# Sparse gated MLP plus layer-normed shared and routed experts, with residual

A Trainium2 kernel in raw Bass, and a series of changes to it. Each change is traced through the code, then its result is given.

The kernel runs four blocks of 512 tokens, and each block walks 212 weight granules through a ring of four slots. SP loads a granule into `raw`, ScalarE or Pool writes a rounded `hi` into `w[0]`, Pool writes the remainder `lo` into `w[1]`, and TensorE forms three matmuls per product into eight PSUM banks. While later granules run, VectorE and ScalarE search the bits of a per-token threshold that keeps half of the gate magnitudes, and the masked products are transposed for the last projection. Several SBUF tensors share bytes in `regions`. Counting semaphores order the engines: `lo_ready`, `granule_used`, `bank_filled` and `bank_emptied` for ring and banks, and further ones for each shared buffer.

## The inputs

The reference program's inputs, by name, type and shape:

~~~text
L0_attn_x: float32 [4, 512, 1024]
L0_attn_w_gate: float32 [2752, 1024]
L0_attn_w_up: float32 [2752, 1024]
L0_attn_w_down: float32 [1024, 2752]
L0_ffn_gate_w: float32 [1024, 8]
L0_ffn_up_w: float32 [1024, 2048]
L0_ffn_down_w: float32 [2048, 1024]
L0_ffn_fc1_w: float32 [1024, 512]
L0_ffn_fc2_w: float32 [512, 1024]
L0_ffn_expert_w: float32 [512, 512]
L0_ffn_ln_gamma: float32 [1024]
L0_ffn_ln_beta: float32 [1024]
~~~

## The kernel

This version passes the check below.

~~~python
from contextlib import ExitStack
import numpy as np
import concourse.bass as bass
from concourse import mybir
F32 = mybir.dt.float32
F32R = mybir.dt.float32r
I32 = mybir.dt.int32
U8 = mybir.dt.uint8
BF16 = mybir.dt.bfloat16
I16 = mybir.dt.int16
ALU = mybir.AluOpType
ACT = mybir.ActivationFunctionType
AX = mybir.AxisListType
P = 128
N = 512
TOKENS, HID = 2048, 1024
GATED, SHARED, LATENT, EXPERTS = 2752, 2048, 512, 8
KEPT = GATED - GATED // 2
EPS = 1e-5
TILES = N // P
BLOCKS = TOKENS // N
HK = HID // P
LK = LATENT // P
GK = -(-GATED // P)
LAST = GATED - (GK - 1) * P
PAD = P - LAST
GC = -(-GATED // N)
TAIL = GATED - (GC - 1) * N
SC = SHARED // N
RING = 4
BITS = 31
STEPS = [(("gate", c), HK) for c in range(GC)]
STEPS += [(("latent", 0), HK), (("hidden", 0), HK), (("hidden", 1), HK),
          (("routed", 0), LK), (("routed", 1), LK), (("shared", 0), HK), (("shared", 1), HK),
          (("hidden", 2), HK), (("hidden", 3), HK), (("shared", 2), HK), (("shared", 3), HK)]
STEPS += [(("up", c), HK) for c in range(GC - 1)]
STEPS += [(("out", 0), GK), (("out", 1), GK)]
START, END, SET = {}, {}, {}
_m = 0
for _s, (_name, _n) in enumerate(STEPS):
    START[_name], END[_name], SET[_name] = _m, _m + _n - 1, _s % 2
    _m += _n
GRANULES = _m
ENDS = sorted(END.values())
INNER = GRANULES - len(STEPS)
TURN_AFTER = [5, 9, 13, 17]
AHEAD = 4
TURN_LEAD = 5
FILLED, USE = {}, {}
USES = [0] * 8
def _fill(key, bank):
    FILLED[key] = len(FILLED)
    USE[key] = (bank, USES[bank])
    USES[bank] += 1
for _name, _n in STEPS[:-2]:
    if _name == ("up", GC - 2):
        for _c in range(AHEAD):
            _fill(("turn", 0, _c), _c)
    for _t in range(TILES):
        _fill((*_name, _t), 4 * SET[_name] + _t)
for _k in range(GK):
    if _k + AHEAD < GK:
        _fill(("turn", 0, _k + AHEAD), 4 + (_k + AHEAD) % 4)
for _t in range(TILES):
    _fill(("out", 0, _t), _t)
for _t in range(TILES):
    for _h in range(2):
        _fill(("token", _t, _h), 2 * (_t % 2) + _h)
for _t in range(TILES):
    _fill(("out", 1, _t), 4 + _t)
FILLS = len(FILLED)
FIRST = [("token", 0), ("token", 1), ("weights", 0), ("token", 2), ("token", 3), ("weights", 1)]
FIRST_AT, _m = {}, 0
for _key in FIRST:
    FIRST_AT[_key] = _m
    _m += 2 if _key[0] == "token" else LK
FIRST_FILLS = _m
FIRST_USES = [2, 2, 2, 2, 2, 2, 2, 2]
def filled(b, key):
    return FIRST_FILLS + b * FILLS + FILLED[key] + 1
def emptied(b, key):
    bank, use = USE[key]
    return bank, 1 + FIRST_USES[bank] + b * USES[bank] + use + 1
def released(b, m):
    return RING + b * INNER + sum(1 for x in range(m + 1) if x not in ENDS)
UP0, OUT0, OUT1 = START[("up", 0)], START[("out", 0)], START[("out", 1)]
HIGH_FROM = {"latent": 0, "hidden": LK, "turn": LK + SC * TILES, "token": LK + SC * TILES + GK}
HIGHS = LK + SC * TILES + GK + 2 * TILES
def highs(b, kind, n):
    return 2 * TILES + b * HIGHS + HIGH_FROM[kind] + n
READ_AT = {END[name] + RING: name for name, _ in STEPS if name[0] not in ("up", "out")}
READ_UP_AT = {END[("up", c)] + (RING if c < GC - 2 else 1): ("up", c) for c in range(GC - 1)}
SEARCH_AT = {END[("gate", GC - 1)] + RING + 1: 0}
while len(SEARCH_AT) < BITS:
    _last = max(SEARCH_AT)
    SEARCH_AT[_last + (3 if _last >= UP0 or len(SEARCH_AT) % 2 else 4)] = len(SEARCH_AT)
SEARCH_FROM, SEARCH_END = min(SEARCH_AT), max(SEARCH_AT) + 3
MASK_AT = {SEARCH_END + 1: 0, SEARCH_END + 2: 1, SEARCH_END + 3: 2, SEARCH_END + 4: GC - 1}
MASK_AT[max(SEARCH_END + 5, END[("up", 3)] + RING + 1)] = 3
MASK_AT[OUT0 + 2] = 4
GATED_AT = {OUT0 - TURN_LEAD + c: c for c in range(GK)}
TURNED_AT = {OUT0 - TURN_LEAD + 3 + c: c for c in range(AHEAD)}
TURNED_AT.update({OUT0 + c: c for c in range(AHEAD, GK)})
assert len(GATED_AT) == GK and len(MASK_AT) == GC
SQUARE_AT = {END[("hidden", i)] + RING + t: (i, t) for i in range(SC) for t in range(TILES)}
GPSIMD_HI = [m for m in range(SEARCH_FROM, OUT0) if m % 3 == 1]
NORM_AT = [OUT0 + 2 + 3 * t for t in range(TILES)]
TOKENS_AT = [OUT0 + 18, OUT0 + 20, OUT1 + 10, OUT1 + 14]
RESIDUAL_LOAD = [UP0 + 10, UP0 + 11, NORM_AT[0] + 3, NORM_AT[1] + 3]
TOKENS_LOAD = [OUT0 + 14, OUT0 + 15, OUT1 + 7, OUT1 + 11]
VECTOR_TILES = (0, 1)
SCALAR_TILES = tuple(t for t in range(TILES) if t not in VECTOR_TILES)
NV, NS = len(VECTOR_TILES), len(SCALAR_TILES)
def scalar_his(b, m):
    return b * (GRANULES - len(GPSIMD_HI)) + sum(1 for x in range(m + 1) if x not in GPSIMD_HI)
def ring_slot_free(eng, raw_loaded, granule_used, bank_filled, b, m):
    eng.wait_ge(raw_loaded[m % RING], 16 * (b * (GRANULES // RING) + m // RING + 1))
    before = m - RING
    if before == -1:
        eng.wait_ge(bank_filled, FIRST_FILLS + b * FILLS)
    elif before < 0:
        eng.wait_ge(granule_used, b * INNER + RING + before + 2)
    elif before in ENDS:
        name = next(s for s in END if END[s] == before)
        eng.wait_ge(bank_filled, filled(b, (*name, TILES - 1)))
    else:
        eng.wait_ge(granule_used, released(b, before))
def searched(k):
    return 1 + k * (3 + NV)
SEARCHES = searched(BITS) + TILES + 4
def program(nc, x, w_gate, w_up, w_down, up_w, down_w, fc1_w, expert_w, fc2_w, gamma, beta, routed_w, y):
    ctx = ExitStack()
    with ctx:
        def sb(name, shape, dt):
            return ctx.enter_context(nc.sbuf_tensor(name, shape, dt))
        def over(name, shape, dt, offset):
            return nc.alloc_sbuf_tensor_at(name, shape, dt, offset=offset)
        def sem(name):
            return ctx.enter_context(nc.semaphore(name))
        size = GK * TILES * P * 4
        acc_at = -(-nc.sbuf_base // 32) * 32
        a_at = acc_at + TILES * HID * 4
        u_at = a_at + size
        rows_at = u_at + size
        sb("regions", [P, (TILES * HID * 4 + 2 * size + 2 * HID * 4) // 4], F32)
        acc = over("acc", [P, TILES, HID], F32, acc_at)
        rows = over("rows", [P, 2, HID], F32, rows_at)
        mag = over("mag", [P, GK, TILES, P], F32, a_at)
        prod = over("prod", [P, GK, TILES, P], F32, u_at)
        prod_t = [over("prod_t0", [P, GK, N], F32R, a_at), over("prod_t1", [P, GK, N], F32R, u_at)]
        hidden = [over(f"hidden{i}", [P, HK, N], F32R, u_at + i * HK * N * 4) for i in range(2)]
        squares = over("squares", [P, HK, N], F32, u_at + HK * N * 4)
        latent = [over("latent0", [P, LK, N], F32R, u_at + 2 * HK * N * 4), over("latent1", [P, LK, N], F32R, rows_at)]
        assert 2 * HK * N + LK * N <= (GK - 2) * TILES * P
        expert_raw = over("expert_raw", [P, LK, N], F32, a_at)
        fc2_raw = over("fc2_raw", [P, LK, HID], F32, a_at + LK * N * 4)
        expert = [over(f"expert{i}", [P, LK, N], F32R, a_at + (3 + i) * LK * N * 4) for i in range(2)]
        fc2 = [over(f"fc2_{i}", [P, LK, HID], F32R, u_at + i * LK * HID * 4) for i in range(2)]
        tok = [sb(f"tok{i}", [P, HK, N], F32R) for i in range(2)]
        raw = sb("raw", [P, RING, N], F32)
        w = [sb(f"w{i}", [P, RING, N], F32R) for i in range(2)]
        positive = sb("positive", [P, GK, TILES, P], U8)
        gamma_all = sb("gamma_all", [P, HID], F32)
        beta_all = sb("beta_all", [P, HID], F32)
        ident = sb("ident", [P, P], F32)
        junk_v = sb("junk_v", [P, GK, P], U8)
        junk_s = sb("junk_s", [P, GK, P], BF16)
        thr = sb("thr", [P, TILES], F32)
        cand = sb("cand", [P, TILES], F32)
        cnt = sb("cnt", [P, TILES], F32)
        step = sb("step", [P, TILES], F32)
        taken = sb("taken", [P, TILES], I32)
        extra = sb("extra", [P, TILES], F32)
        most = sb("most", [P, 32], F32)
        most_t = sb("most_t", [P, 32], F32)
        ties = sb("ties", [P, 1], I32)
        neg = sb("neg", [P, TILES], F32)
        top = sb("top", [P, TILES, 8], F32)
        route = sb("route", [P, TILES], F32)
        stats = sb("stats", [P, TILES, 2, 6], F32)
        mv = sb("mv", [P, TILES, 2], F32)
        var = sb("var", [P, TILES], F32)
        std = sb("std", [P, TILES], F32)
        rstd = sb("rstd", [P, TILES], F32)
        banks = [ctx.enter_context(nc.psum_tensor(f"bank{i}", [P, N], F32)) for i in range(8)]
        raw_loaded = [sem(f"raw_loaded{i}") for i in range(RING)]
        rows_loaded = [sem(f"rows_loaded{i}") for i in range(2)]
        consts_loaded = sem("consts_loaded")
        ident_ready = sem("ident_ready")
        hi_ready = sem("hi_ready")
        lo_ready = sem("lo_ready")
        granule_used = sem("granule_used")
        bank_filled = sem("bank_filled")
        bank_emptied = [sem(f"bank_emptied{i}") for i in range(8)]
        operand_hi = sem("operand_hi")
        hidden_lo = sem("hidden_lo")
        silu_done = sem("silu_done")
        signs_done = sem("signs_done")
        mag_ready = sem("mag_ready")
        route_ready = sem("route_ready")
        search = sem("search")
        counted = sem("counted")
        squared = sem("squared")
        gpsimd_hi = sem("gpsimd_hi")
        gpsimd_turn = sem("gpsimd_turn")
        first_loaded = sem("first_loaded")
        first_hi = sem("first_hi")
        first_lo = sem("first_lo")
        routed_stored = sem("routed_stored")
        kept = sem("kept")
        masked = sem("masked")
        constants_set = sem("constants_set")
        prod_ready = sem("prod_ready")
        norm_step = sem("norm_step")
        std_ready = sem("std_ready")
        apply_step = sem("apply_step")
        tokens_ready = sem("tokens_ready")
        stored = sem("stored")
        def source(m):
            name = max((s for s in START if START[s] <= m), key=lambda s: START[s])
            (kind, i), k = name, m - START[name]
            if kind in ("gate", "up"):
                width = N if i < GC - 1 else TAIL + EXPERTS + TAIL
                src = w_gate if kind == "gate" else w_up
                return src[k * P:(k + 1) * P, i * N:i * N + width], P, width
            if kind == "latent":
                return fc1_w[k * P:(k + 1) * P, :], P, N
            if kind == "hidden":
                return up_w[k * P:(k + 1) * P, i * N:(i + 1) * N], P, N
            if kind == "routed":
                return routed_w[k * P:(k + 1) * P, i * N:(i + 1) * N], P, N
            if kind == "shared":
                k += HK * (i // 2)
                return down_w[k * P:(k + 1) * P, i % 2 * N:(i % 2 + 1) * N], P, N
            n = P if k < GK - 1 else LAST
            return w_down[k * P:k * P + n, i * N:(i + 1) * N], n, N
        def rows_of(t):
            return rows[:, t % 2, :]
        block = ctx.enter_context(nc.Block())
        @block.sync
        def _(sp):
            def load_granule(m):
                src, n, width = source(m % GRANULES)
                if m == START[("routed", 0)]:
                    sp.wait_ge(routed_stored, 16)
                sp.dma_start(raw[0:n, m % RING, 0:width], src).then_inc(raw_loaded[m % RING], 16)
            def load_rows(b, t):
                sp.dma_start(rows_of(t), x[bass.ds(((b % BLOCKS) * TILES + t) * P, P), :])\
                  .then_inc(rows_loaded[t % 2], 16)
            for t in range(2):
                load_rows(0, t)
            sp.dma_start(expert_raw[:, :, :], expert_w.rearrange("(k p) n -> p k n", p=P)).then_inc(first_loaded, 16)
            sp.dma_start(fc2_raw[:, :, :], fc2_w.rearrange("(k p) n -> p k n", p=P)).then_inc(first_loaded, 16)
            sp.dma_start(gamma_all[:, :], gamma.to_broadcast([P, HID])).then_inc(consts_loaded, 16)
            sp.dma_start(beta_all[:, :], beta.to_broadcast([P, HID])).then_inc(consts_loaded, 16)
            for m in range(RING):
                load_granule(m)
            for t in range(2, TILES):
                sp.wait_ge(bank_filled, FIRST_AT[("token", t - 2)] + 2)
                load_rows(0, t)
            for t in range(LK):
                sp.wait_ge(bank_emptied[4 + t], 1 + FIRST_USES[4 + t])
            sp.dma_start(routed_w.rearrange("(k p) n -> p k n", p=P), acc[:, :, :]).then_inc(routed_stored, 16)
            with sp.Fori(0, BLOCKS) as b:
                for m in range(GRANULES):
                    sp.wait_ge(lo_ready, b * GRANULES + m + 1)
                    load_granule(m + RING)
                    for t in range(TILES):
                        if m == RESIDUAL_LOAD[t]:
                            if t < 2:
                                sp.wait_ge(bank_filled, filled(b, ("routed", 1, TILES - 1)))
                            else:
                                sp.wait_ge(apply_step, b * 4 * TILES + 4 * (t - 1))
                            load_rows(b, t)
                        if m == TOKENS_LOAD[t]:
                            if t < 2:
                                sp.wait_ge(apply_step, b * 4 * TILES + 4 * (t + 3))
                            else:
                                sp.wait_ge(bank_filled, filled(b, ("token", t - 2, 1)))
                            load_rows(b + 1, t)
                for t in range(TILES):
                    bank, value = emptied(b, ("out", 1, t))
                    sp.wait_ge(bank_emptied[bank], value)
                    bank, value = emptied(b, ("out", 0, t))
                    sp.wait_ge(bank_emptied[bank], value)
                    sp.dma_start(y[bass.ds((b * TILES + t) * P, P), :], acc[:, t, :]).then_inc(stored, 16)
            for i in range(RING):
                sp.wait_ge(raw_loaded[i], 16 * (BLOCKS * GRANULES // RING + 1))
            sp.wait_ge(stored, 16 * (TILES * BLOCKS + 1))
        @block.gpsimd
        def _(pool):
            pool.memset(ident[:, :], 0.0).then_inc(ident_ready, 1)
            pool.wait_ge(ident_ready, 1)
            pool.affine_select(out=ident[:, :], in_=ident[:, :], compare_op=ALU.not_equal, fill=1.0,
                               base=0, pattern=[[-1, P]], channel_multiplier=1).then_inc(ident_ready, 1)
            for k in range(LK):
                pool.wait_ge(first_hi, 2 * k + 1)
                pool.tensor_tensor(expert[1][:, k, :], expert_raw[:, k, :], expert[0][:, k, :],
                                   ALU.subtract).then_inc(first_lo, 1)
                pool.wait_ge(first_hi, 2 * k + 2)
                for h in range(2):
                    s = slice(h * N, (h + 1) * N)
                    pool.tensor_tensor(fc2[1][:, k, s], fc2_raw[:, k, s], fc2[0][:, k, s],
                                       ALU.subtract).then_inc(first_lo, 1)
            with pool.Fori(0, BLOCKS) as b:
                for m in range(GRANULES):
                    _, n, width = source(m)
                    r = m % RING
                    words, hi, lo = (v[0:n, r, 0:width] for v in (raw, *w))
                    if m in GPSIMD_HI:
                        ring_slot_free(pool, raw_loaded, granule_used, bank_filled, b, m)
                        pool.sem_inc(gpsimd_turn, 1)
                        pool.tensor_scalar(hi, words, 1.0, 1.0, ALU.mult, ALU.mult).then_inc(gpsimd_hi, 1)
                        pool.wait_ge(gpsimd_hi, b * len(GPSIMD_HI) + GPSIMD_HI.index(m) + 1)
                    else:
                        pool.wait_ge(hi_ready, scalar_his(b, m))
                    pool.tensor_tensor(lo, words, hi, ALU.subtract).then_inc(lo_ready, 1)
                    if m in SQUARE_AT:
                        i, t = SQUARE_AT[m]
                        pool.wait_ge(operand_hi, highs(b, "hidden", i * TILES + t + 1))
                        n = i % 2 * TILES + t
                        pool.tensor_tensor(squares[:, n, :], squares[:, n, :], squares[:, n, :],
                                           ALU.mult).then_inc(squared, 1)
                    if m in GATED_AT:
                        c = GATED_AT[m]
                        pool.wait_ge(masked, (b * GC + c // 4 + 1) * TILES)
                        pool.tensor_tensor(prod[:, c, :, :], prod[:, c, :, :], mag[:, c, :, :],
                                           ALU.mult).then_inc(prod_ready, 1)
        @block.scalar
        def _(act):
            def split(b, m):
                _, n, width = source(m)
                r = m % RING
                ring_slot_free(act, raw_loaded, granule_used, bank_filled, b, m)
                act.activation(w[0][0:n, r, 0:width], raw[0:n, r, 0:width], ACT.Copy).then_inc(hi_ready, 1)
            def standard(e, t):
                act.wait_ge(norm_step, 5 * e + 5)
                act.activation(std[:, t:t + 1], var[:, t:t + 1], ACT.Sqrt).then_inc(std_ready, 1)
            def count(b, k, n, t):
                act.wait_ge(search, b * SEARCHES + searched(k) + 1)
                if k or n:
                    act.wait_ge(counted, (b * BITS + k) * NS + n)
                act.activation(junk_s[:, :, :], mag[:, :, t, :], ACT.Sign, scale=-1.0,
                               bias=cand[:, t:t + 1], accum_out=cnt[:, t:t + 1]).then_inc(counted, 1)
            def turn_tokens(t, fills):
                for h in range(2):
                    act.wait_ge(bank_filled, fills[h])
                    half = HK // 2
                    act.activation(tok[0][:, h * half:(h + 1) * half, t * P:(t + 1) * P],
                                   banks[2 * (t % 2) + h][:, :].rearrange("p (k n) -> p k n", n=P),
                                   ACT.Copy).then_inc(operand_hi, 1)
            def read_step(b, name):
                kind, i = name
                if kind == "routed" and i == 0:
                    act.wait_ge(stored, 16 * (b * TILES + 1))
                    act.wait_ge(route_ready, (b + 1) * (TILES + 1))
                for t in range(TILES):
                    bank = USE[(*name, t)][0]
                    if kind == "gate":
                        act.wait_ge(bank_filled, filled(b, (*name, t)))
                        if i < GC - 1:
                            act.activation(mag[:, 4 * i:4 * i + 4, t, :],
                                           banks[bank][:, :].rearrange("p (k n) -> p k n", n=P),
                                           ACT.Silu).then_inc(bank_emptied[bank], 1)
                        else:
                            act.activation(mag[:, GK - 2, t, :], banks[bank][:, 0:P], ACT.Silu).then_inc(silu_done, 1)
                            act.activation(mag[:, GK - 1, t, 0:LAST], banks[bank][:, P:P + LAST],
                                           ACT.Silu).then_inc(silu_done, 1)
                    if kind == "latent":
                        act.wait_ge(bank_filled, filled(b, (*name, t)))
                        act.activation(latent[0][:, t, :], banks[bank][:, :], ACT.Copy).then_inc(operand_hi, 1)
                    if kind == "hidden":
                        n = i % 2 * TILES + t
                        act.wait_ge(bank_filled, filled(b, (*name, t)))
                        act.activation(squares[:, n, :], banks[bank][:, :], ACT.Relu).then_inc(bank_emptied[bank], 1)
                        act.wait_ge(bank_emptied[bank], emptied(b, (*name, t))[1])
                        act.activation(hidden[0][:, n, :], squares[:, n, :],
                                       ACT.Square).then_inc(operand_hi, 1)
                    if kind == "routed":
                        act.wait_ge(bank_filled, filled(b, (*name, t)))
                        act.activation(acc[:, t, i * N:(i + 1) * N], banks[bank][:, :], ACT.Copy,
                                       scale=route[:, t:t + 1]).then_inc(bank_emptied[bank], 1)
            act.sem_inc(stored, 16)
            def first_parts(k):
                act.wait_ge(first_loaded, 32)
                act.activation(expert[0][:, k, :], expert_raw[:, k, :], ACT.Copy).then_inc(first_hi, 1)
                act.activation(fc2[0][:, k, :], fc2_raw[:, k, :], ACT.Copy).then_inc(first_hi, 1)
            def first_copy(h):
                for t in range(LK):
                    act.wait_ge(bank_filled, FIRST_AT[("weights", h)] + t + 1)
                    act.activation(acc[:, t, h * N:(h + 1) * N], banks[4 + t][:, :], ACT.Copy).then_inc(bank_emptied[4 + t], 1)
            def first_tokens(t):
                turn_tokens(t, [FIRST_AT[("token", t)] + 1, FIRST_AT[("token", t)] + 2])
            standard(0, 0)
            first_parts(0)
            first_parts(1)
            standard(1, 1)
            first_tokens(0)
            first_parts(2)
            first_parts(3)
            first_tokens(1)
            standard(2, 2)
            standard(3, 3)
            first_copy(0)
            first_tokens(2)
            first_tokens(3)
            first_copy(1)
            with act.Fori(0, BLOCKS) as b:
                for m in range(GRANULES):
                    if m not in GPSIMD_HI:
                        split(b, m)
                    if m in READ_AT:
                        read_step(b, READ_AT[m])
                    for n, t in enumerate(SCALAR_TILES):
                        if m - n in SEARCH_AT:
                            count(b, SEARCH_AT[m - n], n, t)
                    for t in range(TILES):
                        if m == NORM_AT[t]:
                            standard(TILES + 8 * b + t, t)
                        if m == TOKENS_AT[t]:
                            standard(TILES + 8 * b + TILES + t, t)
                        if m == OUT1 + TURN_AFTER[t] + RING:
                            turn_tokens(t, [filled(b, ("token", t, h)) for h in range(2)])
                    if m in TURNED_AT:
                        c = TURNED_AT[m]
                        n = P if c < GK - 1 else LAST
                        act.wait_ge(bank_filled, filled(b, ("turn", 0, c)))
                        act.activation(prod_t[0][0:n, c, :], banks[USE[("turn", 0, c)][0]][0:n, :], ACT.Copy).then_inc(operand_hi, 1)
        @block.tensor
        def _(pe):
            def product(out, left, right, first, last):
                pe.matmul(out, left[0], right[0], start=first, stop=False)
                pe.matmul(out, left[0], right[1], start=False, stop=False)
                return pe.matmul(out, left[1], right[0], start=False, stop=last)
            def wait_bank(b, key):
                bank, value = emptied(b, key)
                pe.wait_ge(bank_emptied[bank], value - 1)
            def turn_token(t):
                for h in range(2):
                    for k in range(HK // 2):
                        last = pe.transpose(banks[2 * (t % 2) + h][:, k * P:(k + 1) * P],
                                            rows_of(t)[:, (h * HK // 2 + k) * P:(h * HK // 2 + k + 1) * P], ident[:, :])
                    last.then_inc(bank_filled, 1)
            def turn_product(b, c):
                bank = USE[("turn", 0, c)][0]
                wait_bank(b, ("turn", 0, c))
                pe.wait_ge(prod_ready, b * GK + c + 1)
                for t in range(TILES):
                    last = pe.transpose(banks[bank][:, t * P:(t + 1) * P], prod[:, c, t, :], ident[:, :])
                last.then_inc(bank_filled, 1)
            def granule(b, name, k, count):
                kind, i = name
                m = START[name] + k
                _, n, width = source(m)
                r = m % RING
                pe.wait_ge(lo_ready, b * GRANULES + m + 1)
                if kind == "gate" and i == 0 and k == 0:
                    for t in range(TILES):
                        pe.wait_ge(bank_emptied[t], 1 + FIRST_USES[t] + b * USES[t])
                if kind == "routed" and i == 0:
                    bank, value = emptied(b, ("latent", 0, k))
                    pe.wait_ge(bank_emptied[bank], value)
                if kind == "shared":
                    pe.wait_ge(hidden_lo, b * SC * TILES + HK * (i // 2) + k + 2)
                if kind == "out" and i == 0:
                    bank, value = emptied(b, ("turn", 0, k))
                    pe.wait_ge(bank_emptied[bank], value)
                right = [part[0:n, r, 0:width] for part in w]
                for t in range(TILES):
                    if k == 0:
                        wait_bank(b, (*name, t))
                    out = banks[USE[(*name, t)][0]]
                    s = slice(t * P, (t + 1) * P)
                    if kind in ("gate", "up"):
                        last = product(out[:, 0:width], [p[:, k, s] for p in tok], right, k == 0, k == count - 1)
                    elif kind in ("latent", "hidden"):
                        last = product(out[:, :], [p[:, r, s] for p in w], [p[:, k, :] for p in tok],
                                       k == 0, k == count - 1)
                    else:
                        left = {"routed": latent, "shared": hidden, "out": prod_t}[kind]
                        last = product(out[:, :], [p[0:n, k, s] for p in left], right, k == 0, k == count - 1)
                    if k == count - 1:
                        last.then_inc(bank_filled, 1)
                if k < count - 1:
                    last.then_inc(granule_used, 1)
            for s in bank_emptied:
                pe.sem_inc(s, 1)
            pe.sem_inc(granule_used, RING)
            pe.wait_ge(ident_ready, 2)
            for kind, i in FIRST:
                if kind == "token":
                    pe.wait_ge(tokens_ready, i + 1)
                    if i >= 2:
                        for h in range(2):
                            pe.wait_ge(bank_emptied[2 * (i % 2) + h], 2)
                    turn_token(i)
                else:
                    for k in range(LK):
                        pe.wait_ge(first_lo, 3 * k + 2 + i)
                        for t in range(LK):
                            if k == 0 and i:
                                pe.wait_ge(bank_emptied[4 + t], 2)
                            last = product(banks[4 + t][:, :], [p[:, k, t * P:(t + 1) * P] for p in expert],
                                           [p[:, k, i * N:(i + 1) * N] for p in fc2], k == 0, k == LK - 1)
                            if k == LK - 1:
                                last.then_inc(bank_filled, 1)
            with pe.Fori(0, BLOCKS) as b:
                for name, count in STEPS:
                    for k in range(count):
                        granule(b, name, k, count)
                        if 0 <= START[name] + k - (OUT0 - TURN_LEAD) < AHEAD:
                            turn_product(b, START[name] + k - (OUT0 - TURN_LEAD))
                        if name == ("out", 0) and k + AHEAD < GK:
                            turn_product(b, k + AHEAD)
                        if name == ("out", 1) and k in TURN_AFTER:
                            t = TURN_AFTER.index(k)
                            pe.wait_ge(tokens_ready, TILES * (b + 1) + t + 1)
                            for h in range(2):
                                wait_bank(b, ("token", t, h))
                            turn_token(t)
        @block.vector
        def _(dve):
            def moments(e, t, src):
                dve.wait_ge(norm_step, 5 * e + 1)
                for h in range(2):
                    dve.bn_stats(stats[:, t, h, :], src[:, h * N:(h + 1) * N]).then_inc(norm_step, 1)
                dve.drain()
                dve.bn_aggr(mv[:, t, :], stats[:, t, :, :]).then_inc(norm_step, 1)
                dve.wait_ge(norm_step, 5 * e + 4)
                dve.tensor_scalar(var[:, t:t + 1], mv[:, t, 1:2], EPS, None, ALU.add).then_inc(norm_step, 1)
            def inverse(e, t):
                dve.wait_ge(std_ready, e + 1)
                dve.reciprocal(rstd[:, t:t + 1], std[:, t:t + 1]).then_inc(norm_step, 1)
                dve.wait_ge(norm_step, 5 * e + 6)
            def normalise(e, t, loads):
                dve.wait_ge(rows_loaded[t % 2], 16 * loads)
                moments(e, t, rows_of(t))
                inverse(e, t)
                dve.tensor_scalar(rows_of(t), rows_of(t), mv[:, t, 0:1], rstd[:, t:t + 1], ALU.subtract,
                                  ALU.mult).then_inc(tokens_ready, 1)
            def turn_tokens(t, highs):
                for h in range(2):
                    half = HK // 2
                    bank = 2 * (t % 2) + h
                    s = slice(t * P, (t + 1) * P)
                    dve.wait_ge(operand_hi, highs + h + 1)
                    dve.tensor_tensor(tok[1][:, h * half:(h + 1) * half, s],
                                      banks[bank][:, :].rearrange("p (k n) -> p k n", n=P),
                                      tok[0][:, h * half:(h + 1) * half, s], ALU.subtract).then_inc(bank_emptied[bank], 1)
            def read_gate(b, c):
                if c < GC - 1:
                    for t in range(TILES):
                        bank, value = emptied(b, ("gate", c, t))
                        dve.wait_ge(bank_emptied[bank], value)
                    parts = [(slice(4 * c, 4 * c + 4), slice(0, P))]
                else:
                    dve.wait_ge(silu_done, (b + 1) * 2 * TILES)
                    parts = [(GK - 2, slice(0, P)), (GK - 1, slice(0, LAST))]
                for i, (ks, ns) in enumerate(parts):
                    dve.tensor_scalar(positive[:, ks, :, ns], mag[:, ks, :, ns], 0.0, 2.0, ALU.is_ge,
                                      ALU.mult).then_inc(signs_done, 1)
                    dve.wait_ge(signs_done, b * (GC + 1) + c + i + 1)
                    bits = mag[:, ks, :, ns].bitcast(I32)
                    dve.tensor_scalar(bits, bits, 0x7FFFFFFF, None, ALU.bitwise_and).then_inc(mag_ready, 1)
            def read_logits(b):
                for t in range(TILES):
                    bank = USE[("gate", GC - 1, t)][0]
                    dve.max(top[:, t, :], banks[bank][:, TAIL:TAIL + EXPERTS]).then_inc(route_ready, 1)
                dve.wait_ge(route_ready, b * (TILES + 1) + TILES)
                dve.tensor_tensor(route[:, :], top[:, :, 0], top[:, :, 1], ALU.add).then_inc(route_ready, 1)
            def read_step(b, name):
                kind, i = name
                if kind == "gate":
                    read_gate(b, i)
                    if i == GC - 1:
                        read_logits(b)
                        dve.memset(mag[:, GK - 1, :, LAST:P], -1.0).then_inc(mag_ready, 1)
                        dve.memset(prod[:, GK - 1, :, LAST:P], 0.0).then_inc(mag_ready, 1)
                        for t in range(TILES):
                            bank = USE[("gate", GC - 1, t)][0]
                            for ks, ns, first in ((GK - 2, slice(0, P), TAIL + EXPERTS),
                                                  (GK - 1, slice(0, LAST), TAIL + EXPERTS + P)):
                                ins = dve.scalar_tensor_tensor(
                                    out=prod[:, ks, t, ns], in0=positive[:, ks, t, ns], scalar=-1.0,
                                    in1=banks[bank][:, first:first + ns.stop], op0=ALU.add, op1=ALU.mult)
                                ins.then_inc(bank_emptied[bank] if ks == GK - 1 else kept, 1)
                for t in range(TILES):
                    key = (*name, t)
                    bank, value = USE[key][0], emptied(b, key)[1]
                    cols = slice(i % 2 * N, (i % 2 + 1) * N)
                    if kind == "latent":
                        dve.wait_ge(operand_hi, highs(b, kind, t + 1))
                        dve.tensor_tensor(latent[1][:, t, :], banks[bank][:, :], latent[0][:, t, :],
                                          ALU.subtract).then_inc(bank_emptied[bank], 1)
                    if kind == "shared":
                        dve.wait_ge(bank_filled, filled(b, key))
                        over_bank, over_value = emptied(b, ("routed" if i < 2 else "shared", i % 2, t))
                        dve.wait_ge(bank_emptied[over_bank], over_value)
                        dve.tensor_tensor(acc[:, t, cols], banks[bank][:, :], acc[:, t, cols],
                                          ALU.add).then_inc(bank_emptied[bank], 1)
                    if kind == "up":
                        dve.wait_ge(bank_filled, filled(b, key))
                        dve.scalar_tensor_tensor(out=prod[:, 4 * i:4 * i + 4, t, :],
                                                 in0=positive[:, 4 * i:4 * i + 4, t, :], scalar=-1.0,
                                                 in1=banks[bank][:, :].rearrange("p (k n) -> p k n", n=P),
                                                 op0=ALU.add, op1=ALU.mult).then_inc(bank_emptied[bank], 1)
            def settle(b, k):
                at = b * SEARCHES + searched(k) + 1 + NV
                dve.wait_ge(counted, (b * BITS + k + 1) * NS)
                dve.wait_ge(search, at)
                dve.scalar_tensor_tensor(out=step[:, :], in0=cnt[:, :], scalar=float(PAD + 1), in1=cand[:, :],
                                         op0=ALU.is_le, op1=ALU.mult).then_inc(search, 1)
                dve.wait_ge(search, at + 1)
                dve.tensor_tensor(thr[:, :], thr[:, :], step[:, :], ALU.max).then_inc(search, 1)
                dve.wait_ge(search, at + 2)
            def search_bit(b, k):
                at = b * SEARCHES + searched(k)
                dve.wait_ge(search, at)
                dve.tensor_scalar(cand[:, :].bitcast(I32), thr[:, :].bitcast(I32), 1 << (BITS - 1 - k), None,
                                  ALU.bitwise_or).then_inc(search, 1)
                for i, t in enumerate(VECTOR_TILES):
                    dve.wait_ge(search, at + 1 + i)
                    dve.tensor_scalar(junk_v[:, :, :], mag[:, :, t, :], cand[:, t:t + 1], float(1 - (GATED - KEPT)),
                                      ALU.is_lt, ALU.add, accum_out=cnt[:, t:t + 1]).then_inc(search, 1)
            def drop_ties(b):
                at = b * SEARCHES + searched(BITS)
                for t in range(TILES):
                    dve.wait_ge(search, at + t)
                    dve.tensor_scalar(junk_v[:, :, :], mag[:, :, t, :], thr[:, t:t + 1], None, ALU.is_ge, ALU.add,
                                      accum_out=cnt[:, t:t + 1]).then_inc(search, 1)
                dve.wait_ge(search, at + TILES)
                dve.tensor_scalar(extra[:, :], cnt[:, :], -float(KEPT), None, ALU.add).then_inc(search, 1)
                dve.wait_ge(search, at + TILES + 1)
                dve.tensor_reduce(most[:, 0:1], extra[:, :], AX.X, ALU.max).then_inc(search, 1)
                dve.wait_ge(search, at + TILES + 2)
                dve.transpose(most_t[:, :], most[:, :]).then_inc(search, 1)
                dve.wait_ge(search, at + TILES + 3)
                dve.tensor_reduce(ties[:, :], most_t[:, :], AX.X, ALU.max).then_inc(search, 1)
                dve.drain()
                excess = sum(dve.value_load(ties[q:q + 1, 0:1], min_val=0, max_val=GATED) for q in range(0, P, 32))
                with dve.If(excess > 0):
                    dve.scalar_tensor_tensor(out=cand[:, :], in0=thr[:, :], scalar=0.7 * 2.0 ** -23, in1=thr[:, :],
                                             op0=ALU.mult, op1=ALU.add)
                    for t in range(TILES):
                        dve.drain()
                        dve.tensor_scalar(junk_v[:, :, :], mag[:, :, t, :], cand[:, t:t + 1], None, ALU.is_ge,
                                          ALU.add, accum_out=cnt[:, t:t + 1])
                    dve.drain()
                    dve.tensor_scalar(taken[:, :], cnt[:, :], float(KEPT), None, ALU.is_ge)
                    dve.tensor_scalar(neg[:, :], cnt[:, :], -float(KEPT), None, ALU.add)
                    dve.drain()
                    dve.copy_predicated(thr[:, :], taken[:, :], cand[:, :])
                    dve.copy_predicated(extra[:, :], taken[:, :], neg[:, :])
                    dve.drain()
                    dve.tensor_scalar(neg[:, :], thr[:, :], -1.0, None, ALU.mult)
                    equal = junk_v[:, :, :].rearrange("p k n -> p (k n)")
                    rank = junk_s[:, :, :].bitcast(I16).rearrange("p k n -> p (k n)")
                    for t in range(TILES):
                        dve.drain()
                        dve.tensor_scalar(junk_v[:, :, :], mag[:, :, t, :], thr[:, t:t + 1], None, ALU.is_equal)
                        dve.drain()
                        dve.tensor_tensor_scan(rank, equal, equal, 0.0, ALU.add, ALU.max)
                        dve.drain()
                        dve.scalar_tensor_tensor(out=equal, in0=rank, scalar=extra[:, t:t + 1], in1=equal,
                                                 op0=ALU.is_le, op1=ALU.mult)
                        dve.drain()
                        dve.scalar_tensor_tensor(out=mag[:, :, t, :], in0=junk_v[:, :, :], scalar=neg[:, t:t + 1],
                                                 in1=mag[:, :, t, :], op0=ALU.mult, op1=ALU.add)
                    dve.drain()
            def mask(b, g):
                ks = slice(4 * g, min(4 * g + 4, GK))
                for t in range(TILES):
                    bank, value = emptied(b, ("up", g, t) if g < GC - 1 else ("gate", g, t))
                    dve.wait_ge(bank_emptied[bank], value)
                    if g == GC - 1:
                        dve.wait_ge(kept, (b + 1) * TILES)
                    dve.scalar_tensor_tensor(out=prod[:, ks, t, :], in0=mag[:, ks, t, :], scalar=thr[:, t:t + 1],
                                             in1=prod[:, ks, t, :], op0=ALU.is_ge, op1=ALU.mult)\
                       .then_inc(masked, 1)
            def add_out(b, i):
                for t in range(TILES):
                    bank = USE[("out", i, t)][0]
                    dve.wait_ge(bank_filled, filled(b, ("out", i, t)))
                    dve.wait_ge(apply_step, (b * TILES + t + 1) * 4)
                    dve.tensor_tensor(acc[:, t, i * N:(i + 1) * N], banks[bank][:, :], acc[:, t, i * N:(i + 1) * N],
                                      ALU.add).then_inc(bank_emptied[bank], 1)
            def apply_norm(b, t):
                at = (b * TILES + t) * 4
                dve.tensor_scalar(acc[:, t, :], acc[:, t, :], mv[:, t, 0:1], rstd[:, t:t + 1], ALU.subtract,
                                  ALU.mult).then_inc(apply_step, 1)
                dve.wait_ge(apply_step, at + 1)
                dve.tensor_tensor(acc[:, t, :], acc[:, t, :], gamma_all[:, :], ALU.mult).then_inc(apply_step, 1)
                dve.wait_ge(apply_step, at + 2)
                dve.tensor_tensor(acc[:, t, :], acc[:, t, :], beta_all[:, :], ALU.add).then_inc(apply_step, 1)
                dve.wait_ge(apply_step, at + 3)
                dve.wait_ge(rows_loaded[t % 2], 16 * (2 + 4 * b + t // 2 + 1))
                dve.tensor_tensor(acc[:, t, :], acc[:, t, :], rows_of(t), ALU.add).then_inc(apply_step, 1)
            dve.sem_inc(norm_step, 1)
            dve.sem_inc(hidden_lo, 1)
            dve.memset(most[:, :], 0.0).then_inc(constants_set, 1)
            dve.wait_ge(constants_set, 1)
            normalise(0, 0, 1)
            for t in range(1, TILES):
                normalise(t, t, t // 2 + 1)
                turn_tokens(t - 1, 2 * (t - 1))
            turn_tokens(TILES - 1, 2 * (TILES - 1))
            dve.wait_ge(consts_loaded, 32)
            with dve.Fori(0, BLOCKS) as b:
                for m in range(GRANULES):
                    if m in READ_AT and READ_AT[m][0] != "hidden":
                        read_step(b, READ_AT[m])
                    if m - 1 in SQUARE_AT:
                        i, t = SQUARE_AT[m - 1]
                        n = i % 2 * TILES + t
                        dve.wait_ge(squared, b * SC * TILES + i * TILES + t + 1)
                        dve.tensor_tensor(hidden[1][:, n, :], squares[:, n, :], hidden[0][:, n, :],
                                          ALU.subtract).then_inc(hidden_lo, 1)
                    if m in READ_UP_AT:
                        read_step(b, READ_UP_AT[m])
                    if m == SEARCH_FROM:
                        dve.wait_ge(mag_ready, (b + 1) * (GC + 3))
                        dve.memset(thr[:, :], 0.0).then_inc(search, 1)
                    if m in SEARCH_AT:
                        if SEARCH_AT[m]:
                            settle(b, SEARCH_AT[m] - 1)
                        search_bit(b, SEARCH_AT[m])
                    if m == SEARCH_END:
                        settle(b, BITS - 1)
                        drop_ties(b)
                    if m in MASK_AT:
                        mask(b, MASK_AT[m])
                    for t in range(TILES):
                        if m == NORM_AT[t]:
                            for i in (2, 3):
                                bank, value = emptied(b, ("shared", i, t))
                                dve.wait_ge(bank_emptied[bank], value)
                            moments(TILES + 8 * b + t, t, acc[:, t, :])
                        if m == NORM_AT[t] + 2:
                            inverse(TILES + 8 * b + t, t)
                            apply_norm(b, t)
                        if m == TOKENS_AT[t]:
                            normalise(TILES + 8 * b + TILES + t, t, 2 + 4 * b + 2 + t // 2 + 1)
                        if m == OUT1 + TURN_AFTER[t] + RING:
                            turn_tokens(t, highs(b, "token", 2 * t))
                    if m in TURNED_AT:
                        c = TURNED_AT[m]
                        n = P if c < GK - 1 else LAST
                        bank = USE[("turn", 0, c)][0]
                        dve.wait_ge(operand_hi, highs(b, "turn", c + 1))
                        dve.tensor_tensor(prod_t[1][0:n, c, :], banks[bank][0:n, :], prod_t[0][0:n, c, :],
                                          ALU.subtract).then_inc(bank_emptied[bank], 1)
                    if m == OUT1 + RING:
                        add_out(b, 0)
                add_out(b, 1)
def kernel(**inputs):
    import concourse.bacc as bacc
    from concourse.bass_utils import run_bass_kernel_spmd
    a = {k: np.asarray(v) for k, v in inputs.items()}
    arrays = {
        "x": np.ascontiguousarray(a["L0_attn_x"].reshape(TOKENS, HID)),
        "w_gate": np.ascontiguousarray(np.concatenate(
            [a["L0_attn_w_gate"].T, a["L0_ffn_gate_w"], a["L0_attn_w_up"][GATED - TAIL:].T], axis=1)),
        "w_up": np.ascontiguousarray(a["L0_attn_w_up"][:GATED - TAIL].T),
        "w_down": np.ascontiguousarray(a["L0_attn_w_down"].T),
        "up_w": a["L0_ffn_up_w"], "down_w": a["L0_ffn_down_w"], "fc1_w": a["L0_ffn_fc1_w"],
        "expert_w": a["L0_ffn_expert_w"].T, "fc2_w": a["L0_ffn_fc2_w"],
        "gamma": a["L0_ffn_ln_gamma"].reshape(1, HID), "beta": a["L0_ffn_ln_beta"].reshape(1, HID),
    }
    nc = bacc.Bacc("TRN2", target_bir_lowering=False, num_devices=1)
    args = [nc.dram_tensor(f"{k}_dram", v.shape, F32, kind="ExternalInput").ap() for k, v in arrays.items()]
    y = nc.dram_tensor("y_dram", (TOKENS, HID), F32, kind="ExternalOutput").ap()
    routed_w = nc.dram_tensor("routed_w", (LATENT, HID), F32, kind="Internal").ap()
    program(nc, *args, routed_w, y)
    r = run_bass_kernel_spmd(nc, [{f"{k}_dram": np.ascontiguousarray(v) for k, v in arrays.items()}], core_ids=[0])
    return r.results[0]["y_dram"].reshape(a["L0_attn_x"].shape)
~~~

## The check

Each version is built for the chip and then run in the instruction-level simulator with its race detector on. The run must end, and the outputs must be finite and agree with the reference within bounds. A version can fail by a data race (a PSUM bank conflict among them), a semaphore race, a deadlock, NaN or inf, wrong values, a read of memory that it has not written, or a refusal by the build. The simulator fills memory that was never written with NaN and refuses most reads of bytes that still belong to an earlier tile.

## Change 1, to the kernel above

This one passes the check and is taken as given; a later change starts from it.

~~~diff
--- before.py
+++ after.py
@@ -268,7 +268,7 @@
                     for t in range(TILES):
                         if m == RESIDUAL_LOAD[t]:
                             if t < 2:
-                                sp.wait_ge(bank_filled, filled(b, ("routed", 1, TILES - 1)))
+                                sp.wait_ge(hidden_lo, (b + 1) * SC * TILES + 1)
                             else:
                                 sp.wait_ge(apply_step, b * 4 * TILES + 4 * (t - 1))
                             load_rows(b, t)
@@ -309,8 +309,7 @@
                     words, hi, lo = (v[0:n, r, 0:width] for v in (raw, *w))
                     if m in GPSIMD_HI:
                         ring_slot_free(pool, raw_loaded, granule_used, bank_filled, b, m)
-                        pool.sem_inc(gpsimd_turn, 1)
-                        pool.tensor_scalar(hi, words, 1.0, 1.0, ALU.mult, ALU.mult).then_inc(gpsimd_hi, 1)
+                        pool.tensor_copy(hi, words).then_inc(gpsimd_hi, 1)
                         pool.wait_ge(gpsimd_hi, b * len(GPSIMD_HI) + GPSIMD_HI.index(m) + 1)
                     else:
                         pool.wait_ge(hi_ready, scalar_his(b, m))
~~~

## Change 2, to the kernel above

~~~diff
--- before.py
+++ after.py
@@ -29,12 +29,15 @@
 SC = SHARED // N
 RING = 4
 BITS = 31
+TOP_BITS = 15
 STEPS = [(("gate", c), HK) for c in range(GC)]
 STEPS += [(("latent", 0), HK), (("hidden", 0), HK), (("hidden", 1), HK),
           (("routed", 0), LK), (("routed", 1), LK), (("shared", 0), HK), (("shared", 1), HK),
-          (("hidden", 2), HK), (("hidden", 3), HK), (("shared", 2), HK), (("shared", 3), HK)]
-STEPS += [(("up", c), HK) for c in range(GC - 1)]
+          (("hidden", 2), HK), (("hidden", 3), HK), (("up", GC - 2), HK), (("shared", 2), HK), (("shared", 3), HK)]
+STEPS += [(("up", c), HK) for c in range(GC - 2)]
 STEPS += [(("out", 0), GK), (("out", 1), GK)]
+GROUPS = [GC - 2, GC - 1, *range(GC - 2)]
+CHUNKS = [c for g in GROUPS for c in range(4 * g, min(4 * g + 4, GK))]
 START, END, SET = {}, {}, {}
 _m = 0
 for _s, (_name, _n) in enumerate(STEPS):
~~~

The change moves the step `("up", GC - 2)` ahead of the last two shared steps and adds the constants `TOP_BITS`, `GROUPS` and `CHUNKS`. Two things are to be checked: whether `_fill` still numbers the `("turn", 0, c)` entries in `FILLED` and `USE` in the order TensorE fills banks, and whether `READ_UP_AT` and `MASK_AT` still finish each group of `prod` before `GATED_AT` uses it.

`_fill` enters turns 0 to 3 on meeting `("up", GC - 2)`. That step now covers granules 112 to 119, so the turns take `FILLED` 60 to 63, before `("up", 4)` at 64 to 67. TensorE still calls `turn_product` for them at granules 163 to 166. On bank 0, eight uses end with `("hidden", 3)`, then use 8 is the turn and use 9 is `("shared", 2)`.

At granule 120 of block 0 TensorE waits for `bank_emptied[0]` at 1 + 2 + 9 = 12, and the count is 1 + 2 + 8 = 11. The missing increment follows turn 0, which stands behind this wait in TensorE's own stream. VectorE at 120 wants `bank_filled` 81 for `("up", 4)` and finds 16 + 60 + 4 = 80. It never reaches `search_bit` 20 at 122, so ScalarE parks in `count` on `search` 102, and Pool lacks `hi_ready` for 123.

In `MASK_AT`, group 3 moves to 172, behind group 4 at 170. Pool's chunk 12 waits for `masked` 16, which groups 0, 1, 2 and 5 supply, so that count leaves group 3 uncovered. It lies at granule 175, past the stop.

Verdict: it deadlocks.

Result: the version deadlocked.

~~~text
DeadlockException: Deadlock detected!
simulate(): machine quiescent with 31 timeline(s) still parked — deadlock:
  core 0 I-10290: parked on DeviceAcquire { device: Engine { engine: Pool, component: WAIT_STAGE }, role: OTHER, parts: DeviceParts { mask: 65535, mode: 0 } }
  core 0 I-10366: parked on SemWait { wait: SyncWait { sync_type: semaphore, id: 126, ant_name: Some("search"), wait_mode: sem_ge_reg, wait_value: None, wait_reg: Some("Activation_tmp_3675") }, receive_overhead_ns: 4 }
  core 0 I-1896: parked on SemWait { wait: SyncWait { sync_type: semaphore, id: 108, ant_name: Some("hi_ready"), wait_mode: sem_ge_reg, wait_value: None, wait_reg: Some("Pool_tmp_1893") }, receive_overhead_ns: 35 }
[cut]
~~~

## Change 3, to the kernel above

~~~diff
--- before.py
+++ after.py
@@ -160,6 +160,8 @@
         raw = sb("raw", [P, RING, N], F32)
         w = [sb(f"w{i}", [P, RING, N], F32R) for i in range(2)]
         positive = sb("positive", [P, GK, TILES, P], U8)
+        rows = sb("rows", [P, 2, HID], F32)
+        relu2 = rows[:, :, :].rearrange("p a (b n) -> p (a b) n", n=N)
         gamma_all = sb("gamma_all", [P, HID], F32)
         beta_all = sb("beta_all", [P, HID], F32)
         ident = sb("ident", [P, P], F32)
@@ -268,7 +270,7 @@
                     for t in range(TILES):
                         if m == RESIDUAL_LOAD[t]:
                             if t < 2:
-                                sp.wait_ge(bank_filled, filled(b, ("routed", 1, TILES - 1)))
+                                sp.wait_ge(hidden_lo, (b + 1) * SC * TILES + 1)
                             else:
                                 sp.wait_ge(apply_step, b * 4 * TILES + 4 * (t - 1))
                             load_rows(b, t)
~~~

The change rebinds `rows` to a buffer of its own, adds the view `relu2`, and makes the first two residual loads wait on `hidden_lo`. Two things are to be checked: whether the second allocation named `rows` is accepted and fits beside `regions` in SBUF, and whether `hidden_lo` reaches its value only after `turn_token`'s last reads of the `rows` slots being overwritten.

The first `rows` comes from `over` at `rows_at`, the second from `sb`. Each access goes through a Python handle, and `rows_of` and `relu2` now use the second one. `latent[1]` is placed by the number `rows_at` and keeps its bytes inside `regions`. The tiles held 201,236 bytes per partition: 114,688 in `regions`, 32,768 in `tok`, 24,576 in `raw` and `w`, and the rest in smaller tiles. Another 8,192 makes 209,428. The Trainium skill, "SBUF — State Buffer", gives about 208 KiB usable, 212,992 bytes, so it fits.

The slots being overwritten were last read by `turn_token(2)` and `turn_token(3)`, at granules 203 and 207 of the previous block, or before the loop for block 0. `hidden_lo` starts at 1 and gains 16 per block, so (b + 1)·16 + 1 includes the subtraction of `("hidden", 3)`, tile 3. That waits for `squared`, Pool's square for `operand_hi`, and ScalarE's write for a `bank_filled` raised in granule 111 of block b. TensorE's matmuls and transposes complete in program order, so both slots are free at SP's granules 138 and 139.

Verdict: it passes the check.

Result: the version passed the check.

## Change 4, on top of change 3

~~~diff
--- before.py
+++ after.py
@@ -270,7 +270,7 @@
                     for t in range(TILES):
                         if m == RESIDUAL_LOAD[t]:
                             if t < 2:
-                                sp.wait_ge(hidden_lo, (b + 1) * SC * TILES + 1)
+                                sp.wait_ge(bank_filled, filled(b, ("routed", 1, TILES - 1)))
                             else:
                                 sp.wait_ge(apply_step, b * 4 * TILES + 4 * (t - 1))
                             load_rows(b, t)
~~~

The change makes the first two residual loads wait on `bank_filled` for the last tile of `("routed", 1)` instead of on `hidden_lo`. Two things are to be checked: whether that `bank_filled` value comes only after `turn_token`'s last reads of both `rows` slots, and whether no engine has an access to `rows` through `relu2` pending when `load_rows` writes.

Ten steps of four tiles precede `("routed", 1)`, so its tile 3 is fill 43 of the block and the wait is for `bank_filled` 16 + 126b + 44. Only TensorE raises `bank_filled`, on matmuls and transposes in the order in which `FILLED` numbers them. `turn_token` reads the `rows` slots for the last time at granules 203 and 207 of block b - 1, or in the `FIRST` loop for block 0. The awaited fill comes at granule 79 of block b. The Trainium skill, "TensorE: Matmul & The Clock Gate", has matmuls start and end in program order, so both slots have been read.

`relu2` occurs in its own definition, a view that issues no instruction. The Relu is written by `act.activation(squares[:, n, :], banks[bank][:, :], ACT.Relu)`, Pool squares `squares`, and VectorE subtracts from `squares`; that buffer lies in `regions`, apart from `rows`. `latent[1]` also lies there. VectorE's in-place `normalise` of each slot posts `tokens_ready`, which `turn_token` awaits, so that write precedes the same fill. No access is pending when `load_rows` writes.

Verdict: it passes the check.

Result: the version passed the check.

## Change 5, on top of change 3

~~~diff
--- before.py
+++ after.py
@@ -102,7 +102,7 @@
 TURNED_AT = {OUT0 - TURN_LEAD + 3 + c: c for c in range(AHEAD)}
 TURNED_AT.update({OUT0 + c: c for c in range(AHEAD, GK)})
 assert len(GATED_AT) == GK and len(MASK_AT) == GC
-SQUARE_AT = {END[("hidden", i)] + RING + t: (i, t) for i in range(SC) for t in range(TILES)}
+SQUARE_AT = {END[("hidden", i)] + RING + 1 + t: (i, t) for i in range(SC) for t in range(TILES)}
 GPSIMD_HI = [m for m in range(SEARCH_FROM, OUT0) if m % 3 == 1]
 NORM_AT = [OUT0 + 2 + 3 * t for t in range(TILES)]
 TOKENS_AT = [OUT0 + 18, OUT0 + 20, OUT1 + 10, OUT1 + 14]
@@ -141,17 +141,13 @@
         acc_at = -(-nc.sbuf_base // 32) * 32
         a_at = acc_at + TILES * HID * 4
         u_at = a_at + size
-        rows_at = u_at + size
-        sb("regions", [P, (TILES * HID * 4 + 2 * size + 2 * HID * 4) // 4], F32)
+        sb("regions", [P, (TILES * HID * 4 + 2 * size) // 4], F32)
         acc = over("acc", [P, TILES, HID], F32, acc_at)
-        rows = over("rows", [P, 2, HID], F32, rows_at)
+        latent = [over(f"latent{i}", [P, LK, N], F32R, acc_at + i * LK * N * 4) for i in range(2)]
         mag = over("mag", [P, GK, TILES, P], F32, a_at)
         prod = over("prod", [P, GK, TILES, P], F32, u_at)
         prod_t = [over("prod_t0", [P, GK, N], F32R, a_at), over("prod_t1", [P, GK, N], F32R, u_at)]
         hidden = [over(f"hidden{i}", [P, HK, N], F32R, u_at + i * HK * N * 4) for i in range(2)]
-        squares = over("squares", [P, HK, N], F32, u_at + HK * N * 4)
-        latent = [over("latent0", [P, LK, N], F32R, u_at + 2 * HK * N * 4), over("latent1", [P, LK, N], F32R, rows_at)]
-        assert 2 * HK * N + LK * N <= (GK - 2) * TILES * P
         expert_raw = over("expert_raw", [P, LK, N], F32, a_at)
         fc2_raw = over("fc2_raw", [P, LK, HID], F32, a_at + LK * N * 4)
         expert = [over(f"expert{i}", [P, LK, N], F32R, a_at + (3 + i) * LK * N * 4) for i in range(2)]
@@ -320,8 +316,7 @@
                     if m in SQUARE_AT:
                         i, t = SQUARE_AT[m]
                         pool.wait_ge(operand_hi, highs(b, "hidden", i * TILES + t + 1))
-                        n = i % 2 * TILES + t
-                        pool.tensor_tensor(squares[:, n, :], squares[:, n, :], squares[:, n, :],
+                        pool.tensor_tensor(relu2[:, t, :], relu2[:, t, :], relu2[:, t, :],
                                            ALU.mult).then_inc(squared, 1)
                     if m in GATED_AT:
                         c = GATED_AT[m]
@@ -353,8 +348,9 @@
                                    ACT.Copy).then_inc(operand_hi, 1)
             def read_step(b, name):
                 kind, i = name
+                if kind == "latent":
+                    act.wait_ge(stored, 16 * (b * TILES + 1))
                 if kind == "routed" and i == 0:
-                    act.wait_ge(stored, 16 * (b * TILES + 1))
                     act.wait_ge(route_ready, (b + 1) * (TILES + 1))
                 for t in range(TILES):
                     bank = USE[(*name, t)][0]
@@ -372,11 +368,12 @@
                         act.wait_ge(bank_filled, filled(b, (*name, t)))
                         act.activation(latent[0][:, t, :], banks[bank][:, :], ACT.Copy).then_inc(operand_hi, 1)
                     if kind == "hidden":
-                        n = i % 2 * TILES + t
+                        if t == 0:
+                            act.wait_ge(hidden_lo, b * SC * TILES + i * TILES + 1)
                         act.wait_ge(bank_filled, filled(b, (*name, t)))
-                        act.activation(squares[:, n, :], banks[bank][:, :], ACT.Relu).then_inc(bank_emptied[bank], 1)
+                        act.activation(relu2[:, t, :], banks[bank][:, :], ACT.Relu).then_inc(bank_emptied[bank], 1)
                         act.wait_ge(bank_emptied[bank], emptied(b, (*name, t))[1])
-                        act.activation(hidden[0][:, n, :], squares[:, n, :],
+                        act.activation(hidden[0][:, i % 2 * TILES + t, :], relu2[:, t, :],
                                        ACT.Square).then_inc(operand_hi, 1)
                     if kind == "routed":
                         act.wait_ge(bank_filled, filled(b, (*name, t)))
@@ -606,6 +603,12 @@
                                                  in0=positive[:, 4 * i:4 * i + 4, t, :], scalar=-1.0,
                                                  in1=banks[bank][:, :].rearrange("p (k n) -> p k n", n=P),
                                                  op0=ALU.add, op1=ALU.mult).then_inc(bank_emptied[bank], 1)
+                if kind == "hidden":
+                    for t in range(TILES):
+                        n = i % 2 * TILES + t
+                        dve.wait_ge(squared, b * SC * TILES + i * TILES + t + 1)
+                        dve.tensor_tensor(hidden[1][:, n, :], relu2[:, t, :], hidden[0][:, n, :],
+                                          ALU.subtract).then_inc(hidden_lo, 1)
             def settle(b, k):
                 at = b * SEARCHES + searched(k) + 1 + NV
                 dve.wait_ge(counted, (b * BITS + k + 1) * NS)
@@ -709,14 +712,8 @@
             dve.wait_ge(consts_loaded, 32)
             with dve.Fori(0, BLOCKS) as b:
                 for m in range(GRANULES):
-                    if m in READ_AT and READ_AT[m][0] != "hidden":
+                    if m in READ_AT:
                         read_step(b, READ_AT[m])
-                    if m - 1 in SQUARE_AT:
-                        i, t = SQUARE_AT[m - 1]
-                        n = i % 2 * TILES + t
-                        dve.wait_ge(squared, b * SC * TILES + i * TILES + t + 1)
-                        dve.tensor_tensor(hidden[1][:, n, :], squares[:, n, :], hidden[0][:, n, :],
-                                          ALU.subtract).then_inc(hidden_lo, 1)
                     if m in READ_UP_AT:
                         read_step(b, READ_UP_AT[m])
                     if m == SEARCH_FROM:
~~~

The change places `latent` over `acc`, replaces `squares` with `relu2` over `rows`, and moves the `hidden[1]` subtraction into VectorE's `read_step`. Two things are to be checked: whether every write to the shared `acc` and `latent` bytes follows the `routed_w` store and TensorE's routed reads they overwrite, and whether each `relu2` tile is rewritten only after `hidden_lo` shows its last read done.

`latent` covers all 16,384 bytes of `acc`. ScalarE's `stored` wait of 16 in block 0 is met by its own `act.sem_inc(stored, 16)`, so that wait alone does not order `latent` at granule 59 after the `routed_w` store. ScalarE also writes `acc` for `("routed", 0)` at 79 while `("routed", 1)` still reads `latent`. That fault lies beyond granule 71, which no engine gets past.

For `relu2`, ScalarE's tile 0 awaits `hidden_lo` at 4i + 1 in block 0, all earlier subtractions, so the count is right. VectorE, however, now subtracts all four tiles of `("hidden", 0)` at granule 67 and needs `squared` 4, while `SQUARE_AT` places Pool's squares at 68 to 71.

Pool reaches `squared` 3 at granule 70. At 71 it needs `hi_ready` 65; ScalarE has given 64, having split 69 and entered `count` for bit 5. That waits for `search` 27. VectorE left `search` at 24 at granule 66 and raises it next at 69, behind granule 67. VectorE waits on Pool, Pool on ScalarE, ScalarE on VectorE.

Verdict: it deadlocks.

Result: the version deadlocked.

~~~text
DeadlockException: Deadlock detected!
simulate(): machine quiescent with 31 timeline(s) still parked — deadlock:
  core 0 I-10354: parked on SemWait { wait: SyncWait { sync_type: semaphore, id: 126, ant_name: Some("search"), wait_mode: sem_ge_reg, wait_value: None, wait_reg: Some("Activation_tmp_3132") }, receive_overhead_ns: 4 }
  core 0 I-10445: parked on DeviceAcquire { device: Engine { engine: DVE, component: WAIT_STAGE }, role: OTHER, parts: DeviceParts { mask: 65535, mode: 0 } }
  core 0 I-1484: parked on SemWait { wait: SyncWait { sync_type: semaphore, id: 108, ant_name: Some("hi_ready"), wait_mode: sem_ge_reg, wait_value: None, wait_reg: Some("Pool_tmp_1481") }, receive_overhead_ns: 35 }
[cut]
~~~

## Change 6, on top of change 1

This one passes the check and is taken as given; later changes start from it.

~~~diff
--- before.py
+++ after.py
@@ -309,7 +309,8 @@
                     words, hi, lo = (v[0:n, r, 0:width] for v in (raw, *w))
                     if m in GPSIMD_HI:
                         ring_slot_free(pool, raw_loaded, granule_used, bank_filled, b, m)
-                        pool.tensor_copy(hi, words).then_inc(gpsimd_hi, 1)
+                        pool.drain()
+                        pool.tensor_scalar(hi, words, 1.0, 1.0, ALU.mult, ALU.mult).then_inc(gpsimd_hi, 1)
                         pool.wait_ge(gpsimd_hi, b * len(GPSIMD_HI) + GPSIMD_HI.index(m) + 1)
                     else:
                         pool.wait_ge(hi_ready, scalar_his(b, m))
~~~

## Change 7, on top of change 6

~~~diff
--- before.py
+++ after.py
@@ -309,7 +309,7 @@
                     words, hi, lo = (v[0:n, r, 0:width] for v in (raw, *w))
                     if m in GPSIMD_HI:
                         ring_slot_free(pool, raw_loaded, granule_used, bank_filled, b, m)
-                        pool.drain()
+                        pool.sem_inc(gpsimd_turn, 1)
                         pool.tensor_scalar(hi, words, 1.0, 1.0, ALU.mult, ALU.mult).then_inc(gpsimd_hi, 1)
                         pool.wait_ge(gpsimd_hi, b * len(GPSIMD_HI) + GPSIMD_HI.index(m) + 1)
                     else:
~~~

The change replaces Pool's `drain` ahead of the `tensor_scalar` into `hi` with an increment of `gpsimd_turn`. Two things are to be checked: whether semaphore waits alone order the `hi` write after every earlier access to that slot of `w[0]` and the load of `raw`, and whether `gpsimd_turn`, which no engine waits on, can be incremented throughout the loop without a semaphore fault.

A slot of `w[0]` has three earlier users: the `hi` write for granule m - 4, Pool's `lo` subtraction, and TensorE's matmuls. The subtraction waits for `hi_ready` or `gpsimd_hi`; TensorE waits for `lo_ready` at that granule; its last matmul raises `granule_used`, or `bank_filled` at a step's end. For granule 166 the wait is `granule_used` 146 + 188b, which covers granule 162; for 79 it is `bank_filled` 56 + 126b, which covers 75. `raw_loaded[2]` at 16·(53b + 42) covers the load for 166, since SP reloads a slot after `lo_ready`. These waits precede the `tensor_scalar` in Pool's stream, so the whole chain has ended without Pool being idle. The subtraction afterwards waits for `gpsimd_hi`, ordering Pool's own write and read.

`gpsimd_turn` is allocated by `sem("gpsimd_turn")` and incremented by Pool alone, once per `GPSIMD_HI` granule: 39 per block, 156 in four blocks. `raw_loaded` counts to 3,408 per slot, far higher. The increment waits for nothing, one engine alone changes the semaphore, and no decision reads it, so it cannot block or race.

Verdict: it passes the check.

Result: the version passed the check.
